# Small zero matmuls added on the tensor engine after the source sums and the down projection of the wide layer

A Trainium2 kernel in raw Bass, reviewed for correctness before it was run.

## The reference

~~~python
import numpy as np
import jax
import jax.numpy as jnp
def _softmax(x, axis=-1):
    return jax.nn.softmax(x, axis=axis)
def _gelu(x):
    return jax.nn.gelu(x, approximate=True)
def _silu(x):
    return jax.nn.silu(x)
def _sigmoid(x):
    return jax.nn.sigmoid(x)
def _layernorm(x, axis=-1, eps=1e-05):
    m = jnp.mean(x, axis=axis, keepdims=True)
    v = jnp.var(x, axis=axis, keepdims=True)
    return (x - m) / jnp.sqrt(v + eps)
def _scatter_add(tgt, idx, src, axis=0):
    return tgt.at[idx].add(src)
def _segment_sum(src, seg, n):
    return jax.ops.segment_sum(src, seg, n)
kernel_name = 'mk_gnn_preln_d2_gnn_r8_fa6395'
def setup_inputs(seed: int=0):
    np.random.seed(seed)
    _w = jnp.asarray
    def _rec_inputs():
        import jax
        import jax.numpy as jnp
        _gk = jax.random.key(seed)
        x = -0.0003713 + 1 * jax.random.normal(jax.random.fold_in(_gk, 1), (6250, 256), jnp.float32)
        src = jax.random.randint(jax.random.fold_in(_gk, 2), (100000,), 0, 6250, jnp.int32)
        dst = jax.random.randint(jax.random.fold_in(_gk, 3), (100000,), 0, 6250, jnp.int32)
        _o = jnp.argsort(dst, stable=True)
        src = src[_o]
        dst = dst[_o]
        return (x, src, dst)
    x, src, dst = _rec_inputs()
    def _L0_gnn_setup():
        import jax, jax.numpy as jnp
        import numpy as np
        N_NODES = 6250
        N_EDGES = 100000
        D_MODEL = 256
        NUM_HEADS = 8
        HEAD_DIM = D_MODEL // NUM_HEADS
        D_FF = 2 * D_MODEL
        NEG_SLOPE = 0.2
        BN_EPS = 1e-05
        def _batch_norm(h, g, b):
            mean = jnp.mean(h, axis=0)
            var = jnp.mean((h - mean) ** 2, axis=0)
            return (h - mean) * jax.lax.rsqrt(var + BN_EPS) * g + b
        key = jax.random.key(seed)
        ks = jax.random.split(key, 16)
        x = jax.random.normal(ks[0], (N_NODES, D_MODEL), dtype=jnp.float32)
        src = jax.random.randint(ks[1], (N_EDGES,), 0, N_NODES)
        off = jax.random.randint(ks[2], (N_EDGES,), 1, N_NODES)
        dst = (src + off) % N_NODES
        edge_index = jnp.stack([src, dst]).astype(jnp.int64)
        def lin(k, fi, fo):
            s = 1.0 / np.sqrt(fi)
            return jax.random.uniform(k, (fi, fo), jnp.float32, -s, s)
        inp = {'x': x, 'edge_index': edge_index, 'Wq': lin(ks[3], D_MODEL, D_MODEL), 'bq': jnp.zeros((D_MODEL,), jnp.float32), 'Wk': lin(ks[4], D_MODEL, D_MODEL), 'bk': jnp.zeros((D_MODEL,), jnp.float32), 'Wv': lin(ks[5], D_MODEL, D_MODEL), 'bv': jnp.zeros((D_MODEL,), jnp.float32), 'Wo': lin(ks[6], D_MODEL, D_MODEL), 'bo': jnp.zeros((D_MODEL,), jnp.float32), 'W1': lin(ks[7], D_MODEL, D_FF), 'b1': jnp.zeros((D_FF,), jnp.float32), 'W2': lin(ks[8], D_FF, D_MODEL), 'b2': jnp.zeros((D_MODEL,), jnp.float32), 'bn1_g': jnp.ones((D_MODEL,), jnp.float32), 'bn1_b': jnp.zeros((D_MODEL,), jnp.float32), 'bn2_g': jnp.ones((D_MODEL,), jnp.float32), 'bn2_b': jnp.zeros((D_MODEL,), jnp.float32)}
        return inp
    _L0_gnn_all = _L0_gnn_setup()
    _L0_gnn_in = {k: v for k, v in _L0_gnn_all.items() if k in ('Wq', 'bq', 'Wk', 'bk', 'Wv', 'bv', 'Wo', 'bo', 'W1', 'b1', 'W2', 'b2', 'bn1_g', 'bn1_b', 'bn2_g', 'bn2_b')}
    del _L0_gnn_all
    def _L1_gnn_setup():
        import jax, jax.numpy as jnp
        import numpy as np
        N_NODES = 6250
        N_EDGES = 100000
        IN_C, HID_C, OUT_C = (256, 512, 256)
        def _linear_params(key, fan_in, fan_out):
            kw, kb = jax.random.split(key)
            bound = 1.0 / np.sqrt(fan_in)
            w = jax.random.uniform(kw, (fan_in, fan_out), jnp.float32, -bound, bound)
            b = jax.random.uniform(kb, (fan_out,), jnp.float32, -bound, bound)
            return (w, b)
        def _gin_conv(h, src, dst, w, b, eps, n_nodes):
            agg = jax.ops.segment_sum(h[src], dst, num_segments=n_nodes)
            return ((1.0 + eps) * h + agg) @ w + b
        key = jax.random.key(seed)
        ks = jax.random.split(key, 6)
        x = jax.random.normal(ks[0], (N_NODES, IN_C), jnp.float32)
        src = jax.random.randint(ks[1], (N_EDGES,), 0, N_NODES, jnp.int32)
        dst = jax.random.randint(ks[2], (N_EDGES,), 0, N_NODES, jnp.int32)
        w1, b1 = _linear_params(ks[3], IN_C, HID_C)
        w2, b2 = _linear_params(ks[4], HID_C, HID_C)
        w3, b3 = _linear_params(ks[5], HID_C, OUT_C)
        eps = jnp.zeros((), jnp.float32)
        return {'x': x, 'src': src, 'dst': dst, 'w1': w1, 'b1': b1, 'eps1': eps, 'w2': w2, 'b2': b2, 'eps2': eps, 'w3': w3, 'b3': b3, 'eps3': eps}
    _L1_gnn_all = _L1_gnn_setup()
    _L1_gnn_in = {k: v for k, v in _L1_gnn_all.items() if k in ('w1', 'b1', 'eps1', 'w2', 'b2', 'eps2', 'w3', 'b3', 'eps3')}
    del _L1_gnn_all
    return {'x': x, 'src': src, 'dst': dst, 'L0_gnn_Wq': _L0_gnn_in['Wq'], 'L0_gnn_bq': _L0_gnn_in['bq'], 'L0_gnn_Wk': _L0_gnn_in['Wk'], 'L0_gnn_bk': _L0_gnn_in['bk'], 'L0_gnn_Wv': _L0_gnn_in['Wv'], 'L0_gnn_bv': _L0_gnn_in['bv'], 'L0_gnn_Wo': _L0_gnn_in['Wo'], 'L0_gnn_bo': _L0_gnn_in['bo'], 'L0_gnn_W1': _L0_gnn_in['W1'], 'L0_gnn_b1': _L0_gnn_in['b1'], 'L0_gnn_W2': _L0_gnn_in['W2'], 'L0_gnn_b2': _L0_gnn_in['b2'], 'L0_gnn_bn1_g': _L0_gnn_in['bn1_g'], 'L0_gnn_bn1_b': _L0_gnn_in['bn1_b'], 'L0_gnn_bn2_g': _L0_gnn_in['bn2_g'], 'L0_gnn_bn2_b': _L0_gnn_in['bn2_b'], 'L1_gnn_w1': _L1_gnn_in['w1'], 'L1_gnn_b1': _L1_gnn_in['b1'], 'L1_gnn_eps1': _L1_gnn_in['eps1'], 'L1_gnn_w2': _L1_gnn_in['w2'], 'L1_gnn_b2': _L1_gnn_in['b2'], 'L1_gnn_eps2': _L1_gnn_in['eps2'], 'L1_gnn_w3': _L1_gnn_in['w3'], 'L1_gnn_b3': _L1_gnn_in['b3'], 'L1_gnn_eps3': _L1_gnn_in['eps3']}
def reference(x, src, dst, L0_gnn_Wq, L0_gnn_bq, L0_gnn_Wk, L0_gnn_bk, L0_gnn_Wv, L0_gnn_bv, L0_gnn_Wo, L0_gnn_bo, L0_gnn_W1, L0_gnn_b1, L0_gnn_W2, L0_gnn_b2, L0_gnn_bn1_g, L0_gnn_bn1_b, L0_gnn_bn2_g, L0_gnn_bn2_b, L1_gnn_w1, L1_gnn_b1, L1_gnn_eps1, L1_gnn_w2, L1_gnn_b2, L1_gnn_eps2, L1_gnn_w3, L1_gnn_b3, L1_gnn_eps3):
    import jax
    import jax.numpy as jnp
    def _L0_gnn_ref(x, edge_index, Wq, bq, Wk, bk, Wv, bv, Wo, bo, W1, b1, W2, b2, bn1_g, bn1_b, bn2_g, bn2_b):
        import jax, jax.numpy as jnp
        import numpy as np
        N_NODES = 6250
        N_EDGES = 100000
        D_MODEL = 256
        NUM_HEADS = 8
        HEAD_DIM = D_MODEL // NUM_HEADS
        D_FF = 2 * D_MODEL
        NEG_SLOPE = 0.2
        BN_EPS = 1e-05
        def _batch_norm(h, g, b):
            mean = jnp.mean(h, axis=0)
            var = jnp.mean((h - mean) ** 2, axis=0)
            return (h - mean) * jax.lax.rsqrt(var + BN_EPS) * g + b
        N = x.shape[0]
        Qh = (x @ Wq + bq).reshape(N, NUM_HEADS, HEAD_DIM)
        Kh = (x @ Wk + bk).reshape(N, NUM_HEADS, HEAD_DIM)
        Vh = (x @ Wv + bv).reshape(N, NUM_HEADS, HEAD_DIM)
        s = jnp.einsum('nhc,nhc->nh', Qh, Kh) / jnp.sqrt(jnp.float32(HEAD_DIM))
        loops = jnp.arange(N, dtype=edge_index.dtype)
        src = jnp.concatenate([edge_index[0], loops])
        dst = jnp.concatenate([edge_index[1], loops])
        alpha = jax.nn.leaky_relu(s[src] + s[dst], NEG_SLOPE)
        m = jax.ops.segment_max(alpha, dst, num_segments=N)
        e = jnp.exp(alpha - m[dst])
        denom = jax.ops.segment_sum(e, dst, num_segments=N)
        a = e / denom[dst]
        msg = Vh[src] * a[:, :, None]
        attn = jax.ops.segment_sum(msg, dst, num_segments=N).reshape(N, D_MODEL)
        h = attn @ Wo + bo
        h = x + h
        h = _batch_norm(h, bn1_g, bn1_b)
        h2 = jax.nn.relu(h @ W1 + b1) @ W2 + b2
        h = _batch_norm(h + h2, bn2_g, bn2_b)
        return h
    def _L1_gnn_ref(x, src, dst, w1, b1, eps1, w2, b2, eps2, w3, b3, eps3):
        import jax, jax.numpy as jnp
        import numpy as np
        N_NODES = 6250
        N_EDGES = 100000
        IN_C, HID_C, OUT_C = (256, 512, 256)
        def _linear_params(key, fan_in, fan_out):
            kw, kb = jax.random.split(key)
            bound = 1.0 / np.sqrt(fan_in)
            w = jax.random.uniform(kw, (fan_in, fan_out), jnp.float32, -bound, bound)
            b = jax.random.uniform(kb, (fan_out,), jnp.float32, -bound, bound)
            return (w, b)
        def _gin_conv(h, src, dst, w, b, eps, n_nodes):
            agg = jax.ops.segment_sum(h[src], dst, num_segments=n_nodes)
            return ((1.0 + eps) * h + agg) @ w + b
        n = x.shape[0]
        h = jax.nn.relu(_gin_conv(x, src, dst, w1, b1, eps1, n))
        h = jax.nn.relu(_gin_conv(h, src, dst, w2, b2, eps2, n))
        return _gin_conv(h, src, dst, w3, b3, eps3, n)
    edge_index = jnp.stack([src, dst])
    h = jnp.maximum(_layernorm(x, axis=-1), 0.0)
    x = x + _L0_gnn_ref(h, edge_index, L0_gnn_Wq, L0_gnn_bq, L0_gnn_Wk, L0_gnn_bk, L0_gnn_Wv, L0_gnn_bv, L0_gnn_Wo, L0_gnn_bo, L0_gnn_W1, L0_gnn_b1, L0_gnn_W2, L0_gnn_b2, L0_gnn_bn1_g, L0_gnn_bn1_b, L0_gnn_bn2_g, L0_gnn_bn2_b)
    h = jnp.maximum(_layernorm(x, axis=-1), 0.0)
    x = x + _L1_gnn_ref(h, src, dst, L1_gnn_w1, L1_gnn_b1, L1_gnn_eps1, L1_gnn_w2, L1_gnn_b2, L1_gnn_eps2, L1_gnn_w3, L1_gnn_b3, L1_gnn_eps3)
    return x
_drawn_inputs = setup_inputs
def setup_inputs(seed=0):
    import zlib
    import numpy as np
    out = dict(_drawn_inputs(seed))
    spreads = {'L0_gnn_bq': (0.0, 2.0),
     'L0_gnn_bk': (0.0, 2.0),
     'L0_gnn_bv': (0.0, 2.0),
     'L0_gnn_bo': (0.0, 2.0),
     'L0_gnn_b1': (0.0, 2.0),
     'L0_gnn_b2': (0.0, 2.0),
     'L0_gnn_bn1_g': (1.0, 0.6),
     'L0_gnn_bn1_b': (0.0, 2.0),
     'L0_gnn_bn2_g': (1.0, 0.2),
     'L0_gnn_bn2_b': (0.0, 0.1)}
    factors = {'L0_gnn_Wq': 70.419,
     'L0_gnn_Wk': 69.318,
     'L0_gnn_Wv': 65.067,
     'L0_gnn_Wo': 61.564,
     'L0_gnn_W1': 64.103,
     'L0_gnn_W2': 61.376,
     'L1_gnn_b1': 6.045,
     'L1_gnn_b2': 61.946,
     'L1_gnn_b3': 200.0}
    for name, (base, spread) in spreads.items():
        noise = np.random.default_rng([zlib.crc32(name.encode()), seed]).standard_normal(out[name].shape)
        drawn = base * np.exp(spread * noise) if base else spread * noise
        out[name] = jnp.asarray(drawn.astype(out[name].dtype))
    for name, factor in factors.items():
        out[name] = (out[name] * factor).astype(out[name].dtype)
    return out
~~~

## The kernel before

This version passed the check below.

Parts that the change does not touch are left out, as marked.

~~~python
import concourse.bass as bass
from concourse import mybir
from contextlib import ExitStack
import itertools
from collections import namedtuple
F32 = mybir.dt.float32
F32R = mybir.dt.float32r
BF16 = mybir.dt.bfloat16
I32 = mybir.dt.int32
ALU = mybir.AluOpType
ACT = mybir.ActivationFunctionType
AX = mybir.AxisListType
N = 6250
E = 100000
D = 256
HEADS = 8
DH = D // HEADS
DFF = 512
HID = 512
P = 128
NB = 125
BLOCKS = N // NB
PAIRS = BLOCKS // 2
NU = 2 * NB
UNITS = N // NU
UNIT_PAIRS = UNITS // 2
T = 17
RE = T * P
TW = D + HEADS
EPP = 800
EP = E // EPP
REC = 4
GATHERED = 16 * T
BIG = 1.0e30
LN_EPS = 1e-5
BN_EPS = 1e-5
SLOPE = 0.2
GD = 5
GB = NB // GD
CODES = BLOCKS * GD
CAP = 128
ROW = 16
ROWS = CAP // ROW
FAR = 1.0e6
OV = 32
CHUNK = NB
CHUNKS_G = 10
PER_CHUNK = CHUNK // GB
CUTS = CHUNKS_G
PARTS = [(0, 9), (9, 18), (18, 26), (26, 34), (34, 42), (42, 50)]
PART = 9
RING = 3
HIGH = -4096
TABLED = 4
PERIOD = 3
GATHERED_AT = 1
TABLED_BLOCKS = [BLOCKS - 2 * TABLED + 1 + 2 * d for d in range(TABLED)]
DENSE_BLOCKS = [b for b in range(BLOCKS) if b % PERIOD != GATHERED_AT]
BUILT = sorted({*DENSE_BLOCKS, *TABLED_BLOCKS})
DENSE = len(BUILT)
AHEAD = 8
WAIT_REGISTERS = itertools.count()
# ... lines 63 to 80 left out
def build(nc, x, src, dst, Wq, bq, Wk, bk, Wv, bv, Wo, bo, W1, b1, W2, b2, g1, be1, g2, be2,
          w1, c1, eps1, w2, c2, eps2, w3, c3, eps3, out):
    edges = nc.dram_tensor("edge_records", (E + RE, REC), I32).ap()
    table0 = nc.dram_tensor("table0", (N, TW), F32).ap()
    table1 = nc.dram_tensor("table1", (N, 2 * D), F32R).ap()
    table2 = nc.dram_tensor("table2", (N, HID), F32).ap()
    table3 = nc.dram_tensor("table3", (N, D), F32).ap()
    x1 = nc.dram_tensor("x1", (N, D), F32).ap()
    pairs = nc.dram_tensor("pair_records", (E // ROW + ROWS, 2 * ROW), F32).ap()
    adjacency = nc.dram_tensor("adjacency", (BLOCKS, P, BLOCKS * NB), BF16).ap()
    spare = nc.dram_tensor("spare", (16, P), F32).ap()
    spare_rows = iter(range(16))
    with ExitStack() as ctx:
        def sb(name, shape, dt=F32):
            return ctx.enter_context(nc.sbuf_tensor(name, shape, dt))
        banks = [ctx.enter_context(nc.psum_tensor(f"bank{n}", [P, 512], F32)) for n in range(8)]
        columns = ctx.enter_context(ExitStack())
        arena = columns.enter_context(nc.sbuf_tensor("arena", [P, 2 * N], F32, side="right"))
# ... lines 99 to 103 left out
        minus_base = sb("minus_base", [P, BLOCKS])
        zeros = sb("zeros", [P, 512], BF16)
        eps_ln = sb("eps_ln", [P, 1])
        eps_bn = sb("eps_bn", [P, 1])
# ... lines 108 to 119 left out
        def early_sb(name, shape, dt=F32):
            return early.enter_context(nc.sbuf_tensor(name, shape, dt))
# ... lines 122 to 134 left out
        def phase_semaphores(phase, clear_later=False):
# ... lines 136 to 141 left out
            def sem(name):
                in_use.append(nc.alloc_semaphore(name))
# ... lines 144 to 158 left out
        with ExitStack() as phase:
# ... lines 160 to 188 left out
            def early_tile(name, shape, dt=F32):
                return phase.enter_context(nc.sbuf_tensor(name, shape, dt))
# ... lines 191 to 250 left out
            def _(pool):
# ... lines 252 to 260 left out
                pool.iota(minus_base[:, :], pattern=[[-NB, BLOCKS]], base=0, channel_multiplier=0,
                          allow_small_or_imprecise_dtypes=True).then_inc(masks, 1)
                pool.memset(zeros[:, :], 0.0).then_inc(masks, 1)
                pool.memset(eps_ln[:, :], LN_EPS).then_inc(masks, 1)
                pool.memset(eps_bn[:, :], BN_EPS).then_inc(masks, 1)
# ... lines 266 to 376 left out
        with ExitStack() as phase:
# ... lines 378 to 387 left out
            def tile(name, shape, dt=F32):
                return phase.enter_context(nc.sbuf_tensor(f"d_{name}", shape, dt))
            HOT = 8
# ... lines 391 to 398 left out
            HALVES = [(g, min(g + 2, GB)) for g in range(0, GB, 2)]
            NH = len(HALVES)
            POOL_FROM = 12
# ... lines 402 to 530 left out
        with ExitStack() as phase:
# ... lines 532 to 534 left out
            def tiles(name, shape):
                return [phase.enter_context(nc.sbuf_tensor(f"{name}{s}", shape, F32)) for s in range(2)]
# ... lines 537 to 541 left out
            x_sb = [phase.enter_context(nc.sbuf_tensor(f"x_sb{u}", [NB, D], F32)) for u in range(4)]
# ... lines 543 to 641 left out
        with ExitStack() as phase:
# ... lines 643 to 645 left out
            def tiles(name, shape, dt=F32):
                return [phase.enter_context(nc.sbuf_tensor(f"a_{name}{s}", shape, dt)) for s in range(2)]
# ... lines 648 to 676 left out
            pause = phase.enter_context(nc.sbuf_tensor("a_pause", [P, 1], F32))
            column_bf = phase.enter_context(nc.sbuf_tensor("column_bf", [P, P], BF16))
            selected = tiles("selected", [NB, HEADS + 1])
            self_alpha = phase.enter_context(nc.sbuf_tensor("self_alpha", [NB, BLOCKS, HEADS], F32))
            score_parts = phase.enter_context(nc.sbuf_tensor("score_parts", [NB, BLOCKS, 3, HEADS], BF16))
            score_rest = phase.enter_context(nc.sbuf_tensor("score_rest", [NB, BLOCKS, HEADS], F32))
            turn_ps, acc_ps, mix_ps, node_ps = banks[0:2], banks[2:4], banks[4:6], banks[6:8]
            spread_sum = phase.enter_context(nc.sbuf_tensor("a_spread_sum", [P, T, 2 * HEADS], F32))
            CHUNKS = [(c, min(c + 4, T)) for c in range(0, T, 4)]
            QUARTERS = [(0, 4), (4, 8), (8, 12), (12, T)]
            NQ = len(QUARTERS)
            SPREAD = 3 * 2 * HEADS
            SPLIT = 512 // SPREAD
            HALVES = [(0, SPLIT), (SPLIT, T)]
            SELECT, FACTOR, CARRY = SPREAD * SPLIT, SPREAD * (T - SPLIT), SPREAD * (T - SPLIT) + HEADS * T
            MOST = 4 * BLOCKS
# ... lines 693 to 977 left out
            def _(act):
# ... lines 979 to 987 left out
                def prepare(s):
# ... lines 989 to 994 left out
                    for c, (j0, j1) in enumerate(CHUNKS):
                        act.wait_ge(T_ready[s], before * len(CHUNKS) + c + 1)
                        act.activation(onehotT[s][:, j0:j1, :].rearrange("p j e -> p (j e)"),
                                       turn_ps[c % 2][0:NB, 0:(j1 - j0) * P], ACT.Copy).then_inc(
                                           T_copied[s] if j1 < T else prepared[s], 1)
                    next_round(act, rounds[s])
# ... lines 1001 to 1045 left out
            def _(pe):
# ... lines 1047 to 1062 left out
                def prepare(s, chunks):
# ... lines 1064 to 1068 left out
                    for c in chunks:
# ... lines 1070 to 1072 left out
                        for j in range(j0, j1):
                            last = pe.matmul(turn_ps[c % 2][:, (j - j0) * P:(j - j0 + 1) * P], onehot_bf[s][:, j, :], identity_bf[:, :],
                                             start=True, stop=True)
                        last.then_inc(T_ready[s], 1)
# ... lines 1077 to 1163 left out
        with ExitStack() as phase:
# ... lines 1165 to 1171 left out
            hidden = [phase.enter_context(nc.sbuf_tensor(f"hidden{s}", [P, 4, NU], F32)) for s in range(2)]
# ... lines 1173 to 1249 left out
        rows_first = first_rows.enter_context(nc.sbuf_tensor("rows_first", [NB, BLOCKS, 2 * D], F32R))
        with ExitStack() as phase:
# ... lines 1252 to 1254 left out
            def tiles(name, shape, count=2):
                return [phase.enter_context(nc.sbuf_tensor(f"g_{name}{s}", shape, F32)) for s in range(count)]
# ... lines 1257 to 1270 left out
            HEAD = 8
# ... lines 1272 to 1385 left out
        def mixed_layer(n, table):
# ... lines 1387 to 1391 left out
            with ExitStack() as phase:
# ... lines 1393 to 1395 left out
                def tiles(name, shape, dt=F32, count=2):
                    return [phase.enter_context(nc.sbuf_tensor(f"l{n}_{name}{s}", shape, dt)) for s in range(count)]
                QUARTERS = [(0, 4), (4, 8), (8, 12), (12, T)]
                NQ = len(QUARTERS)
                record_loaded, round_gathered = pair("record_loaded"), pair("round_gathered")
                GATHERS = 1 if halves else 2
# ... lines 1402 to 1419 left out
                work = phase.enter_context(nc.sbuf_tensor(f"l{n}_work", [P, 3036 + 2 * D], F32))
# ... lines 1421 to 1436 left out
                onehot = tiles("onehot", [P, T, NB], kind)
                sum_ps, turn_ps, product_ps, hidden_ps = banks[0:2], banks[2:4], banks[4:6], banks[6:8]
                target = table2 if n == 0 else out
                def place(b, j):
# ... lines 1441 to 1629 left out
                def _(act):
# ... lines 1631 to 1660 left out
                    def copy_turned(k):
                        act.wait_ge(sum_turned[k.s], k.i + 2)
                        act.activation(zT[k.s][:, :, :].rearrange("p k n -> p (k n)"), turn_ps[k.s][:, 0:k_tiles * NB],
                                       ACT.Copy).then_inc(zT_ready[k.s], 1)
                    def rectify(k):
# ... lines 1666 to 1687 left out
                def _(pe):
# ... lines 1689 to 1701 left out
                    def sums(k):
# ... lines 1703 to 1720 left out
                        else:
                            pe.matmul(total, zeros[:, 0:NB], zeros[:, 0:row_width], start=True, stop=True)
                            with pe.Fori(lo, hi, RE) as at:
                                g = buffer_of(k)
# ... lines 1725 to 1735 left out
                                pe.reg_add(emptied[g], emptied[g], 1)
                        pe.matmul(sum_ps[k.s][0:NB, 0:2], zeros[:, 0:NB], zeros[:, 0:2], start=False, stop=True,
                                  skip_group_check=True).then_inc(sums_ready[k.s], 1)
                    def turn(k):
                        pe.wait_ge(z_ready[k.s], k.i + 1)
                        for m in range(k_tiles):
                            last = pe.transpose(turn_ps[k.s][:, m * NB:(m + 1) * NB], z[k.s][:, m * P:(m + 1) * P], identity[0:NB, 0:NB])
                        last.then_inc(sum_turned[k.s], 1)
                    def up(k):
# ... lines 1745 to 1761 left out
        def wide_layer(n, table, w):
            k_tiles = w // P
            with ExitStack() as phase:
# ... lines 1765 to 1767 left out
                def tiles(name, shape):
                    return [phase.enter_context(nc.sbuf_tensor(f"l{n}_{name}{s}", shape, F32)) for s in range(2)]
                QUARTERS = [(0, 4), (4, 8), (8, 12), (12, T)]
                NQ = len(QUARTERS)
# ... lines 1772 to 1789 left out
                w3_sb = phase.enter_context(nc.sbuf_tensor(f"l{n}_w3_sb", [P, 4, D], F32))
                c2_sb = phase.enter_context(nc.sbuf_tensor(f"l{n}_c2_sb", [NB, HID], F32))
                onehot = tiles("onehot", [P, T, NB])
                gathered = phase.enter_context(nc.sbuf_tensor(f"l{n}_gathered", [P, T * w], F32))[:, :]
                source_rows = tiles("source_rows", [NB, w])
                source_cut = phase.enter_context(nc.sbuf_tensor(f"l{n}_source_cut", [NB, w], F32))
                source = [phase.enter_context(nc.sbuf_tensor(f"l{n}_source{r}", [NB, 2 * w], F32R)) for r in range(2)]
                packed = phase.enter_context(nc.sbuf_tensor(f"l{n}_packed", [P, TABLED, 4 * NB], BF16))
                part = [phase.enter_context(nc.sbuf_tensor(f"l{n}_part{r}", [P, TABLED, NB], F32R)) for r in range(2)]
                few_record = phase.enter_context(nc.sbuf_tensor(f"l{n}_few_record", [OV, REC], I32))
                few_relative = phase.enter_context(nc.sbuf_tensor(f"l{n}_few_relative", [OV, 1], F32))
                few_onehot = phase.enter_context(nc.sbuf_tensor(f"l{n}_few_onehot", [OV, NB], F32))
                few_rows = phase.enter_context(nc.sbuf_tensor(f"l{n}_few_rows", [OV, w], F32))
                sum_ps, turn_ps, product_ps, tabled_ps = banks[0:2], banks[2], banks[3], banks[4:8]
                def tabled(s, i):
                    return s == 1 and isinstance(i, int) and i >= PAIRS - TABLED
# ... lines 1806 to 1906 left out
                            return
                        t = record_of(s, i)
                        with pool.Fori(lo, hi, RE) as at:
                            wait_apart(pool, record_loaded[t], count_of(pool, rounds[t]) * 16 + 16, 16)
                            before = count_of(pool, filled)
                            for q, (j0, j1) in enumerate(QUARTERS):
                                wait_apart(pool, quarters_used, before * NQ + q + 1, 1)
                                for j in range(j0, j1):
                                    pool.indirect_dma_start(
                                        out=gathered[:, j * w:(j + 1) * w], out_offset=None, in_=table,
                                        in_offset=bass.IndirectOffsetOnAxis(ap=record[t][:, j, 0:1], axis=0),
                                    ).then_inc(rows_gathered[q], 16)
                                    if j == QUARTERS[2][1]:
                                        found = load_next(s, i)
                            pool.reg_add(rounds[t], rounds[t], 1)
                            pool.reg_add(filled, filled, 1)
                        keep(found)
                    keep(edge_range(pool, 0, 0))
                    over_steps(pool, [(gather, 0)])
                @block.vector
                def _(dve):
                    order = InOrder(dve, dve_order)
                    rounds, seen, used = counters(dve, "dve_r"), counters(dve, "dve_s"), counter(dve, "dve_g")
                    for s in range(2):
                        dve.sem_inc(own_used[s], 1)
                        dve.sem_inc(sums_read[s], 1)
                        dve.sem_inc(lower_ready[s], 1)
                    few = counter(dve, "dve_f")
                    def onehot_few(s, i, lo, hi):
                        with dve.Fori(lo, hi, OV) as at:
                            before = few_of(dve, few)
                            dve.wait_ge(few_loaded, before * 16 + 16)
                            dve.wait_ge(few_used, before + 1)
                            order.step(dve.tensor_scalar(few_relative[:, :], few_record[:, 1:2].bitcast(F32),
                                                         minus_base[0:OV, bass.ds(2 * i + s, 1)], None, ALU.add))
                            dve.tensor_scalar(few_onehot[:, :], column[0:OV, 0:NB], few_relative[:, :], None,
                                              ALU.is_equal).then_inc(few_ready, 1)
                            dve.reg_add(few, few, 1)
                            order.restart()
                    def rounds_of(s, i):
                        lo, hi = edge_range(dve, s, i)
                        if tabled(s, i):
                            onehot_few(s, i, lo, hi)
                            return
                        t = record_of(s, i)
                        with dve.Fori(lo, hi, RE) as at:
                            before = count_of(dve, rounds[t])
                            dve.wait_ge(record_loaded[t], before * 16 + 16)
                            order.step(dve.tensor_scalar(relative[t][:, :], record[t][:, :, 1].bitcast(F32),
                                                         minus_base[:, bass.ds(2 * i + s, 1)], None, ALU.add))
                            dve.wait_ge(quarters_used, count_of(dve, seen[t]) * NQ + NQ)
                            for j in range(T):
                                last = dve.tensor_scalar(onehot[t][:, j, :], column[:, 0:NB], relative[t][:, j:j + 1], None, ALU.is_equal)
                            last.then_inc(onehot_ready[t], 1)
                            dve.reg_add(rounds[t], rounds[t], 1)
                            dve.reg_add(used, used, 1)
                            dve.reg_mov(seen[t], count_of(dve, used))
                            order.restart()
                    def split_source(r, a, u):
                        v = u * 2 + a // 2
                        dve.wait_ge(rows_loaded[r], v * 16 + 16)
                        if r == 1 or not isinstance(u, int) or v > 0:
                            dve.wait_ge(upper_cast[1 - r], v + r)
                        dve.wait_ge(source_used[r], v + 1)
                        order.step(dve.tensor_scalar(source_cut[:, :].bitcast(I32), source_rows[r][:, :].bitcast(I32), HIGH, None, ALU.bitwise_and))
                        dve.sem_inc(rows_cut, 1)
                        order.step(dve.tensor_tensor(source[r][:, w:2 * w], source_rows[r][:, :], source_cut[:, :], ALU.subtract))
                        dve.sem_inc(rows_split[r], 1)
                        order.restart()
                    def finish(s, i):
                        if isinstance(i, int) and i == 0:
                            dve.wait_ge(weights_loaded, 32)
                        dve.wait_ge(sums_ready[s], i + 1)
                        dve.wait_ge(own_loaded[s], (i + 1) * 16)
                        dve.wait_ge(sum_turned[s], i + 1)
                        order.step(dve.scalar_tensor_tensor(z[s][:, :], own[s][:, :], one_eps[0:NB, n:n + 1],
                                                            total_of(s, i)[0:NB, 0:w], ALU.mult, ALU.add))
                        dve.sem_inc(sums_read[s], 1)
                        order.step(dve.tensor_tensor(z[s][:, :], z[s][:, :], c2_sb[:, :], ALU.add))
                        dve.sem_inc(z_ready[s], 1)
                        dve.sem_inc(own_used[s], 1)
                        order.restart()
                    def halve(s, i):
                        dve.wait_ge(result_ready[s], i + 2)
                        dve.wait_ge(upper_ready[s], i + 1)
                        order.step(dve.tensor_scalar(upper[s][:, :].bitcast(I32), result[s][:, :].bitcast(I32), HIGH, None, ALU.bitwise_and))
                        dve.sem_inc(upper_cut[s], 1)
                        dve.tensor_tensor(rows_last[:, bass.ds(2 * i + s, 1), D:2 * D].rearrange("p o c -> p (o c)"), result[s][:, :],
                                          upper[s][:, :], ALU.subtract).then_inc(lower_ready[s], 1)
                        order.restart()
                    over_steps(dve, [(rounds_of, 0), (finish, 1), (halve, 4)], split_source, 6, AHEAD + 1)
                @block.scalar
                def _(act):
                    for s in range(2):
                        act.sem_inc(result_ready[s], 1)
                        act.sem_inc(upper_ready[s], 1)
                        first_store(act, stored[s])
                    def copy_turned(s, i):
                        act.wait_ge(sum_turned[s], i + 2)
                        act.activation(zT[s][:, :, :].rearrange("p k n -> p (k n)"), turn_ps[:, 0:k_tiles * NB],
                                       ACT.Relu).then_inc(zT_ready[s], 1)
                    def store(s, i):
                        act.wait_ge(product[s], i + 1)
                        act.wait_ge(lower_ready[s], i + 1)
                        act.wait_ge(stored[s], (i + 1) * 16)
                        act.activation(result[s][:, :], product_ps[0:NB, 0:D], ACT.Copy).then_inc(result_ready[s], 1)
                        act.wait_ge(result_ready[s], i + 2)
                        act.dma_start(block_rows(table3, 2 * i + s), result[s][:, :]).then_inc(stored[s], 16)
                    def keep_upper(s, i):
                        act.wait_ge(upper_cut[s], i + 1)
                        act.activation(rows_last[:, bass.ds(2 * i + s, 1), 0:D].rearrange("p o c -> p (o c)"), upper[s][:, :],
                                       ACT.Copy).then_inc(upper_ready[s], 1)
                    def load_parts(u):
                        width = min(4, BLOCKS - 4 * u) * NB if isinstance(u, int) else 4 * NB
                        act.dma_start(packed[:, :, 0:width],
                                      adjacency.rearrange("(d k) p x -> k p d x", k=2)[1, :, PAIRS - TABLED:PAIRS, bass.ds(u * (4 * NB), width)]
                                      ).then_inc(part_loaded, 16)
                    def load_source(r, m):
                        act.dma_start(source_rows[r][:, :], block_rows(table, m)).then_inc(rows_loaded[r], 16)
                    def cast_source(r, a, u):
                        v = u * 2 + a // 2
                        act.wait_ge(part_loaded, u * 16 + 16)
                        act.wait_ge(source_used[r], v + 1)
                        act.activation(part[r][:, :, :], packed[:, :, a * NB:(a + 1) * NB], ACT.Copy).then_inc(part_cast[r], 1)
                        act.wait_ge(rows_cut, v * 2 + r + 1)
                        act.activation(source[r][:, 0:w], source_cut[:, :], ACT.Copy).then_inc(upper_cast[r], 1)
                        static = isinstance(u, int)
                        if not static or 4 * u + a + 2 < BLOCKS:
                            act.wait_ge(rows_split[r], v + 1)
                            load_source(r, u * 4 + a + 2)
                        if a == 3 and (not static or 4 * u + 4 < BLOCKS):
                            for k in range(2):
                                act.wait_ge(part_cast[k], u * 2 + 2)
                            load_parts(u + 1)
                    def load_weights(s, i):
                        if isinstance(i, int) and i == 0 and s == 0:
                            act.dma_start(w3_sb[:, :, :], w3.rearrange("(k p) n -> p k n", p=P)).then_inc(weights_loaded, 16)
                            act.dma_start(c2_sb[:, :], c2.partition_broadcast(NB)).then_inc(weights_loaded, 16)
                    for r in range(2):
                        load_source(r, r)
                    load_parts(0)
                    over_steps(act, [(load_weights, 0), (copy_turned, 1), (store, 2), (keep_upper, 5)], cast_source, AHEAD, AHEAD + 1)
                    for s in range(2):
                        act.wait_ge(stored[s], 16 * (PAIRS + 1))
                @block.tensor
                def _(pe):
                    rounds, emptied = counters(pe, "pe_r"), counter(pe, "pe_g")
                    pe.sem_inc(quarters_used, NQ)
                    for s in range(2):
                        pe.sem_inc(round_gathered[s], 1)
                        pe.sem_inc(sum_turned[s], 1)
                    few = counter(pe, "pe_f")
                    pe.sem_inc(few_used, 1)
                    for r in range(2):
                        pe.sem_inc(source_used[r], 1)
                    def rounds_of(s, i):
                        rows = gathered.rearrange("p (j c) -> p j c", c=w)
                        total = total_of(s, i)
                        lo, hi = edge_range(pe, s, i)
                        if tabled(s, i):
                            with pe.Fori(lo, hi, OV) as at:
                                before = few_of(pe, few)
                                pe.wait_ge(few_ready, before + 1)
                                pe.wait_ge(few_gathered, before * 16 + 16)
                                pe.matmul(total[0:NB, 0:w], few_onehot[:, :], few_rows[:, :], start=False, stop=False,
                                          skip_group_check=True).then_inc(few_used, 1)
                                pe.reg_add(few, few, 1)
                        else:
                            t = record_of(s, i)
                            pe.wait_ge(sums_read[s], i + 1)
                            pe.matmul(total[0:NB, 0:w], zeros[:, 0:NB], zeros[:, 0:w], start=True, stop=True)
                            with pe.Fori(lo, hi, RE) as at:
                                pe.wait_ge(onehot_ready[t], count_of(pe, rounds[t]) + 1)
                                before = count_of(pe, emptied)
                                for q, (j0, j1) in enumerate(QUARTERS):
                                    pe.wait_ge(rows_gathered[q], (before + 1) * (16 * (j1 - j0)))
                                    for j in range(j0, j1):
                                        last = pe.matmul(total[0:NB, 0:w], onehot[t][:, j, :], rows[:, j, :], start=False,
                                                         stop=(j == T - 1), skip_group_check=True)
                                        if j == T - 2:
                                            last.then_inc(round_gathered[t], 1)
                                    last.then_inc(quarters_used, 1)
                                    if q < NQ - 1:
                                        wait_apart(pe, quarters_used, before * NQ + NQ + q + 1, NQ)
                                pe.reg_add(rounds[t], rounds[t], 1)
                                pe.reg_add(emptied, emptied, 1)
                        pe.matmul(total[0:NB, 0:2], zeros[:, 0:NB], zeros[:, 0:2], start=False, stop=True,
                                  skip_group_check=True).then_inc(sums_ready[s], 1)
                    def source_sums(r, a, u):
                        v = u * 2 + a // 2
                        first = isinstance(u, int) and u == 0 and a == 0
                        pe.wait_ge(part_cast[r], v + 1)
                        pe.wait_ge(rows_split[r], v + 1)
                        pe.wait_ge(upper_cast[r], v + 1)
                        for d in range(TABLED):
                            for half in range(2):
                                last = pe.matmul(tabled_ps[d][0:NB, 0:w], part[r][0:NB, d, :], source[r][:, half * w:(half + 1) * w],
                                                 start=(first and half == 0), stop=False, skip_group_check=True)
                        last.then_inc(source_used[r], 1)
                        pe.wait_ge(source_used[r], v + 2)
                    def turn(s, i):
                        pe.wait_ge(z_ready[s], i + 1)
                        if s == 1 or not isinstance(i, int) or i > 0:
                            pe.wait_ge(zT_ready[1 - s], i + s)
                        for k in range(k_tiles):
                            last = pe.transpose(turn_ps[:, k * NB:(k + 1) * NB], z[s][:, k * P:(k + 1) * P], identity[0:NB, 0:NB])
                        last.then_inc(sum_turned[s], 1)
                    def down(s, i):
                        if isinstance(i, int) and i == 0:
                            pe.wait_ge(weights_loaded, 32)
                        pe.wait_ge(zT_ready[s], i + 1)
                        pe.wait_ge(result_ready[1 - s], i + 1 + s)
                        for k in range(4):
                            last = pe.matmul(product_ps[0:NB, 0:D], zT[s][:, k, :], w3_sb[:, k, :], start=(k == 0), stop=(k == 3))
                        last.then_inc(product[s], 1)
                        pe.wait_ge(product[s], i + 1)
                    over_steps(pe, [(rounds_of, 0), (turn, 1), (down, 2)], source_sums, 6)
        mixed_layer(0, table1)
        first_rows.close()
        rows_last = ctx.enter_context(nc.sbuf_tensor("rows_last", [NB, BLOCKS, 2 * D], F32R))
        wide_layer(1, table2, HID)
        mixed_layer(2, table3)
_INS = ['x', 'src', 'dst', 'L0_gnn_Wq', 'L0_gnn_bq', 'L0_gnn_Wk', 'L0_gnn_bk', 'L0_gnn_Wv', 'L0_gnn_bv', 'L0_gnn_Wo', 'L0_gnn_bo',
        'L0_gnn_W1', 'L0_gnn_b1', 'L0_gnn_W2', 'L0_gnn_b2', 'L0_gnn_bn1_g', 'L0_gnn_bn1_b', 'L0_gnn_bn2_g', 'L0_gnn_bn2_b',
        'L1_gnn_w1', 'L1_gnn_b1', 'L1_gnn_eps1', 'L1_gnn_w2', 'L1_gnn_b2', 'L1_gnn_eps2', 'L1_gnn_w3', 'L1_gnn_b3', 'L1_gnn_eps3']
def kernel(**inputs):
    import numpy as np
    import concourse.bacc as bacc
    from concourse.bass_utils import run_bass_kernel_spmd
    nc = bacc.Bacc("TRN2", target_bir_lowering=False, num_devices=1)
    arrays, args = {}, []
    for name in _INS:
        a = np.ascontiguousarray(inputs[name])
        if a.ndim == 0:
            a = a.reshape(1)
        arrays[f"in_{name}"] = a
        args.append(nc.dram_tensor(f"in_{name}", a.shape, mybir.dt.from_np(a.dtype), kind="ExternalInput").ap())
    args.append(nc.dram_tensor("out_0", (N, D), F32, kind="ExternalOutput").ap())
    build(nc, *args)
    r = run_bass_kernel_spmd(nc, [arrays], core_ids=[0])
    return r.results[0]["out_0"]
~~~

## The change

In the wide GIN layer, the tensor engine now issues a two-column bf16 matmul of zeros after each group of table matmuls in `source_sums` and after each `down` projection. Each follows the engine's wait on its own completion semaphore. The result goes to columns 510:512 of `turn_ps`, which the transposes never use, so no value the layer computes should depend on it. No semaphore or buffer is added.

~~~diff
--- before.py
+++ after.py
@@ -2103,8 +2103,9 @@
                                 last = pe.matmul(tabled_ps[d][0:NB, 0:w], part[r][0:NB, d, :], source[r][:, half * w:(half + 1) * w],
                                                  start=(first and half == 0), stop=False, skip_group_check=True)
                         last.then_inc(source_used[r], 1)
                         pe.wait_ge(source_used[r], v + 2)
+                        pe.matmul(turn_ps[0:NB, 510:512], zeros[:, 0:NB], zeros[:, 0:2], start=True, stop=True)
                     def turn(s, i):
                         pe.wait_ge(z_ready[s], i + 1)
                         if s == 1 or not isinstance(i, int) or i > 0:
                             pe.wait_ge(zT_ready[1 - s], i + s)
@@ -2119,8 +2120,9 @@
                         for k in range(4):
                             last = pe.matmul(product_ps[0:NB, 0:D], zT[s][:, k, :], w3_sb[:, k, :], start=(k == 0), stop=(k == 3))
                         last.then_inc(product[s], 1)
                         pe.wait_ge(product[s], i + 1)
+                        pe.matmul(turn_ps[0:NB, 510:512], zeros[:, 0:NB], zeros[:, 0:2], start=True, stop=True)
                     over_steps(pe, [(rounds_of, 0), (turn, 1), (down, 2)], source_sums, 6)
         mixed_layer(0, table1)
         first_rows.close()
         rows_last = ctx.enter_context(nc.sbuf_tensor("rows_last", [NB, BLOCKS, 2 * D], F32R))
~~~

## The check

The check is the build for the chip, then a run in the instruction-level simulator with its race detector on. The run must end, and the outputs must be finite and agree with the reference within bounds. The ways it can end:

A. it passes
B. a data race: two accesses to the same memory (SBUF, PSUM or DRAM) that nothing orders, a PSUM bank conflict among them
C. a semaphore race: a wait that different increments can meet, or an increment or clear that is not ordered with a wait and can change what the wait sees
D. deadlock or hang: instructions wait on each other for ever, whether the build finds the cycle, the simulator stops, or the run times out
E. NaN or inf turns up in an output or on the way
F. wrong values: finite, but they differ from the reference by more than the check allows
G. a read of memory that was never written or still holds another tile's data, or an access out of bounds
H. the build refuses the kernel: no space, an operand or instruction that the hardware rules do not allow, or a check of the builder such as low-precision accumulation
I. the chip stops the program with an error

## The review, before the run

**What is new.** There are two copies of `pe.matmul(turn_ps[0:NB, 510:512], zeros[:, 0:NB], zeros[:, 0:2], start=True, stop=True)`. Neither increments a semaphore, and neither is directly preceded by a wait on a reader of `turn_ps`.

**Shapes and dtypes: safe.** `zeros` is [128, 512] bf16 and is filled in the first phase. The contraction is 128, the output is [125, 2] fp32, and columns 510:512 lie inside the [P, 512] bank. The kernel already issues the same operand pair into its sum banks.

**Values: safe.** Here `k_tiles` = 512/128 = 4, so the transposes fill and ScalarE reads columns 0:500. Columns 510:512 are never read.

**Written-bits: safe.** `start=True` clears the bits of bank 2, not its data. Only transposes write that bank and none of them accumulates. The open sums sit in `banks[0:2]` and `banks[4:8]`, and `product_ps` is bank 3, so no accumulation group loses its bits.

**Semaphores: safe.** No count changes. `product`, `source_used`, `sum_turned` and `zT_ready` keep their totals, so no new deadlock or ambiguous wait appears.

**Write after write on PE: safe.** The zero matmuls and the transposes are on one engine in program order. The existing zero-start matmul followed by accumulating matmuls relies on the same order.

**Bank 2 between PE and ScalarE: least trusted.** `turn_ps` is a single bank, `banks[2]`, shared by both parities. ScalarE reads it with `turn_ps[:, 0:k_tiles * NB]` in `copy_turned`. The Trainium skill's PSUM page says a TensorE write and a ScalarE read in the same bank and 32-partition quadrant collide even at disjoint columns. An output of 125 partitions touches all four quadrants, and ScalarE reads all 128 partitions. The unused columns therefore give no protection; a semaphore must separate the two accesses.

Before the change, the protection was the wait in `turn`: `pe.wait_ge(zT_ready[1 - s], i + s)`. The previous copy had to finish before PE wrote the bank again. The new writes come outside that wait.

Take the stages in listed order, with PE running `turn(1,3)` and then `down(0,3)`:
- `turn(1,3)` raises `sum_turned[1]` to 5. This releases `copy_turned(1,3)`, which waits for `i + 2` = 5, and ScalarE starts reading bank 2.
- `down(0,3)` waits for `zT_ready[0]` >= 4, the earlier block's copy. It also waits for `result_ready[1]` >= 4, the seed plus three older stores. Neither implies that `copy_turned(1,3)` has finished.
- `pe.wait_ge(product[s], i + 1)` waits for PE's own matmuls and says nothing about ScalarE.
- The zero matmul then writes bank 2. The wait that covers this copy is `zT_ready[1]` >= 4 in `turn(0,4)`, which comes later.

If the hidden `over_steps` ran the deepest stage first, `down` would already have waited for the latest copy, and its zero matmul would be ordered.

The one in `source_sums` does not have that excuse. It waits on `part_cast`, `rows_split`, `upper_cast` and `source_used`, never on `zT_ready`. The ScalarE waits could order it by accident only if `cast_source` always followed the latest `copy_turned` in ScalarE's program. No visible line establishes that.

The reverse direction is fine: a zero matmul precedes the next transpose on PE, and that transpose's `sum_turned` orders the next copy after it.

**Timing.** Four fp32 matmuls in `down` may often outlast the copy, so an overlap in time is not certain on every trip. ScalarE can also be held up by `store` or `cast_source`. There are about 50 trips of each kind, and no semaphore edge closes any of them. The main way this passes is a detector that compares only bytes, or only overlaps in simulated time.

**Phase end: safe.** The last zero matmul precedes the next layer's PE work, and ScalarE there does not run `copy_turned`.

Chances: A 18%, B 75%, C 1%, D 2%, E 0.5%, F 1%, G 0.5%, H 1.5%, I 0.5%.

Forecast: B

## The result

The version failed with a data race.

~~~text
PsumBankConflict: PSUM bank conflict (core 0): PE WRITE(bank2) and the earlier Activation READ(bank2) both use PSUM bank 2, partitions 0-31, and nothing orders them: the earlier instruction is Activation instruction #2643 and engine PE is only synchronized with Activation instructions through #2641. Two engines may not access one 2048-byte PSUM bank within the same 32-partition quadrant at the same time, reads included and whether or not their bytes overlap (here partitions 0-127 on Activation and 0-124 on PE): the bank is one single-ported RAM per partition and the hardware does not arbitrate. On trn2 the NEFF runs to completion and NRT reports TRAINIUM_NC_ERROR_TYPE_PSUM_COLLISION (NRT_EXEC_COMPLETED_WITH_ERR, code 1004), a colliding read can return corrupted data and a colliding Activation or DVE write is mostly dropped; measured for every pairing of a PE write, an Activation read or write and a DVE read or write in one block, clean across quadrants and across banks. Order the two with a semaphore wait, or put them on different banks. (neuron-cc's scheduler fences such pairs, in a pass concourse does not run; Tile serializes the accesses to each PSUM bank.)
Prior Instruction I-28471 : ACT Activation wait:S[l1_sum_turned0]>=2 out=[dt.float32@l1_zT0_set:[[500, 128], [1, 500]]] in=[dt.float32@bank2_set:[[512, 128], [1, 500]], 0, 1, 0] func=ActivationFunctionType.Relu  update:S[l1_zT_ready0]++1
Current Instruction I-29272 :  PE Matmult wait:S[l1_source_used1]>=6 out=[dt.float32@bank2_set+510:[[512, 125], [1, 2]]] in=[dt.bfloat16@zeros_set:[[512, 128], [1, 2]], dt.bfloat16@zeros_set:[[512, 128], [1, 125]]] start_tensor_calc=True stop_tensor_calc=True tile_size=(128, 128) tile_position=(0, 0) 
~~~

## The repair

A later version passed the same check. Against the failing version:

~~~diff
--- before.py
+++ after.py
@@ -2068,18 +2068,20 @@
                                 before = few_of(pe, few)
                                 pe.wait_ge(few_ready, before + 1)
                                 pe.wait_ge(few_gathered, before * 16 + 16)
                                 pe.matmul(total[0:NB, 0:w], few_onehot[:, :], few_rows[:, :], start=False, stop=False,
                                           skip_group_check=True).then_inc(few_used, 1)
                                 pe.reg_add(few, few, 1)
                         else:
                             t = record_of(s, i)
                             pe.wait_ge(sums_read[s], i + 1)
+                            if not isinstance(i, int) or 0 < 2 * i + s <= BLOCKS - AHEAD:
+                                pe.wait_ge(source_used[1 - s], i + s + AHEAD // 2 + 1)
                             pe.matmul(total[0:NB, 0:w], zeros[:, 0:NB], zeros[:, 0:w], start=True, stop=True)
                             with pe.Fori(lo, hi, RE) as at:
                                 pe.wait_ge(onehot_ready[t], count_of(pe, rounds[t]) + 1)
                                 before = count_of(pe, emptied)
                                 for q, (j0, j1) in enumerate(QUARTERS):
                                     pe.wait_ge(rows_gathered[q], (before + 1) * (16 * (j1 - j0)))
                                     for j in range(j0, j1):
                                         last = pe.matmul(total[0:NB, 0:w], onehot[t][:, j, :], rows[:, j, :], start=False,
                                                          stop=(j == T - 1), skip_group_check=True)
@@ -2097,37 +2099,35 @@
                         first = isinstance(u, int) and u == 0 and a == 0
                         pe.wait_ge(part_cast[r], v + 1)
                         pe.wait_ge(rows_split[r], v + 1)
                         pe.wait_ge(upper_cast[r], v + 1)
                         for d in range(TABLED):
                             for half in range(2):
                                 last = pe.matmul(tabled_ps[d][0:NB, 0:w], part[r][0:NB, d, :], source[r][:, half * w:(half + 1) * w],
                                                  start=(first and half == 0), stop=False, skip_group_check=True)
                         last.then_inc(source_used[r], 1)
-                        pe.wait_ge(source_used[r], v + 2)
-                        pe.matmul(turn_ps[0:NB, 510:512], zeros[:, 0:NB], zeros[:, 0:2], start=True, stop=True)
                     def turn(s, i):
                         pe.wait_ge(z_ready[s], i + 1)
                         if s == 1 or not isinstance(i, int) or i > 0:
                             pe.wait_ge(zT_ready[1 - s], i + s)
                         for k in range(k_tiles):
                             last = pe.transpose(turn_ps[:, k * NB:(k + 1) * NB], z[s][:, k * P:(k + 1) * P], identity[0:NB, 0:NB])
                         last.then_inc(sum_turned[s], 1)
                     def down(s, i):
                         if isinstance(i, int) and i == 0:
                             pe.wait_ge(weights_loaded, 32)
                         pe.wait_ge(zT_ready[s], i + 1)
                         pe.wait_ge(result_ready[1 - s], i + 1 + s)
                         for k in range(4):
                             last = pe.matmul(product_ps[0:NB, 0:D], zT[s][:, k, :], w3_sb[:, k, :], start=(k == 0), stop=(k == 3))
                         last.then_inc(product[s], 1)
-                        pe.wait_ge(product[s], i + 1)
-                        pe.matmul(turn_ps[0:NB, 510:512], zeros[:, 0:NB], zeros[:, 0:2], start=True, stop=True)
+                        if not isinstance(i, int) or 2 * i + s + 2 + AHEAD < BLOCKS:
+                            pe.wait_ge(product[s], i + 1)
                     over_steps(pe, [(rounds_of, 0), (turn, 1), (down, 2)], source_sums, 6)
         mixed_layer(0, table1)
         first_rows.close()
         rows_last = ctx.enter_context(nc.sbuf_tensor("rows_last", [NB, BLOCKS, 2 * D], F32R))
         wide_layer(1, table2, HID)
         mixed_layer(2, table3)
 _INS = ['x', 'src', 'dst', 'L0_gnn_Wq', 'L0_gnn_bq', 'L0_gnn_Wk', 'L0_gnn_bk', 'L0_gnn_Wv', 'L0_gnn_bv', 'L0_gnn_Wo', 'L0_gnn_bo',
         'L0_gnn_W1', 'L0_gnn_b1', 'L0_gnn_W2', 'L0_gnn_b2', 'L0_gnn_bn1_g', 'L0_gnn_bn1_b', 'L0_gnn_bn2_g', 'L0_gnn_bn2_b',
         'L1_gnn_w1', 'L1_gnn_b1', 'L1_gnn_eps1', 'L1_gnn_w2', 'L1_gnn_b2', 'L1_gnn_eps2', 'L1_gnn_w3', 'L1_gnn_b3', 'L1_gnn_eps3']
~~~

## Which parts matter

Each of these was run through the same check:

- only the part of the repair at lines 2077 to 2077 (from `pe.matmul(total[0:NB, 0:w], zeros[:, 0:NB], zeros[:, 0:w], start=True,`) of the failing version: failed with a data race, as before
- only the part of the repair at lines 2106 to 2107 (from `pe.wait_ge(source_used[r], v + 2)`) of the failing version: failed with a data race, as before
- only the part of the repair at lines 2123 to 2124 (from `pe.wait_ge(product[s], i + 1)`) of the failing version: failed with a data race, as before
- the repair without its part at lines 2077 to 2077 (from `pe.matmul(total[0:NB, 0:w], zeros[:, 0:NB], zeros[:, 0:w], start=True,`) of the failing version: passed the check
- the repair without its part at lines 2106 to 2107 (from `pe.wait_ge(source_used[r], v + 2)`) of the failing version: failed with a data race, as before
- the repair without its part at lines 2123 to 2124 (from `pe.wait_ge(product[s], i + 1)`) of the failing version: failed with a data race, as before

## Why

**The fault.** The added line `pe.matmul(turn_ps[0:NB, 510:512], zeros[:, 0:NB], zeros[:, 0:2], start=True, stop=True)` appears in both `source_sums` and `down`. It writes `banks[2]`, the single bank that `copy_turned` reads through `turn_ps[:, 0:k_tiles * NB]`.

The columns are disjoint. ScalarE reads 0 to 499 and the matmul writes 510 and 511. The partitions are not: ScalarE covers 0-127 and PE covers 0-124, so all four quadrants are shared. PSUM conflicts go by bank and quadrant, so the unused columns give no protection.

Before the change, PE wrote this bank in this layer only inside `turn`, behind `pe.wait_ge(zT_ready[1 - s], i + s)` on every turn after the first. That wait makes the previous copy finish first. The new writes are outside it.

**The reported trip.**
- The prior instruction waits for `l1_sum_turned0` >= 2. `copy_turned` waits for `i + 2`, so it is `copy_turned(0, 0)`, the first copy. Its data comes from `turn(0, 0)`, which raises that semaphore from its seed 1 to 2.
- The current instruction carries the wait `l1_source_used1` >= 6. In `source_sums` the wait is for `v + 2`, so r = 1 and v = 4. If r is the parity of a, as the reload `load_source(r, u * 4 + a + 2)` suggests, then u = 2 and a = 1, which is source block 9.
- On that trip PE has waited for `part_cast`, `rows_split`, `upper_cast` and its own `source_used`. None of them is raised by `copy_turned`. The tool puts PE's knowledge of ScalarE at #2641, and the copy is #2643. Which instruction #2641 is was not shown.

The wait just before the new matmul concerns PE's own earlier matmuls and says nothing about ScalarE. The same holds for `pe.wait_ge(product[s], i + 1)` in `down`.

**What the runs decide.** Applying only the repair's part at 2106-2107 still failed with a data race, and so did applying only the part at 2123-2124. The repair without either one also failed. The repair without 2077 passed. Both zero matmuls therefore race, each by itself, and removing one is not enough.

The message for the `down` matmul alone was not printed, so its trip is not known. The race there indicates that `down` is not always ordered after the latest copy. That agrees with `down` following a newer `turn` in program order.

**What is beside the point.** The repair also drops the `source_used` wait, makes the `product` wait conditional, and adds a `source_used` wait in `rounds_of`. The version before the change had both original waits, lacked the added one and had no zero matmuls, and it passed. Deleting the two matmuls alone is thus enough. The wait edits play no part in this fault; the one at 2077 was run and found unnecessary for the check.

The repair is a cure for this fault: the conflicting writes are gone, so this conflict is not merely hidden from the detector.

**Not settled.** Keeping the zero matmuls behind a wait for the latest `zT_ready`, or moving them to a bank with no reader in flight, was not run. Such a wait also depends on the stage order in `over_steps`, which is left out.

## On a chip

It can do harm on a chip: the Trainium skill's PSUM page reports that a TensorE write against a ScalarE read in one bank and quadrant raises an error (status 1004) even at disjoint columns, and that the colliding read mostly gets wrong data, which here would go into `zT`. Whether the two would meet in time on a given trip is not shown, since the check reports missing order.

## The review in hindsight

The review was right, and the deciding step was to treat the bank as the thing to order: "The unused columns therefore give no protection; a semaphore must separate the two accesses." It then listed the waits before each new matmul and found none that guarantees the latest copy has finished. It rated the `source_sums` matmul as the one without an excuse, and the report names that one. Its caution about stage order in `down` was resolved by the runs: that matmul races too.

One claim went too far: "There are about 50 trips of each kind, and no semaphore edge closes any of them." The report is against the first copy, `copy_turned(0, 0)`, and comes at r = 1, v = 4. A `source_sums` trip issued before `turn(0, 0)` has no copy of this layer in flight to collide with, so not every trip is exposed.

## What to carry to other kernels

When a change adds any matmul into a PSUM bank, even a dummy one into spare columns, list every other engine that reads or writes that bank and find the wait that orders each of them. Disjoint columns do not help within a 32-partition quadrant. A wait by the tensor engine on its own completion does not by itself say what ScalarE or VectorE has finished, and a wait placed before one writer of a bank need not cover a new writer elsewhere in the program.
